# A change to a kernel

A Trainium2 kernel in raw Bass. Each change is traced through the code before it is run; then its result is given, and at the end why.

## The inputs

From the reference program:

~~~python
kernel_name = 'mk_flamingo_gated_d1_seqx_r4_3d3011'
~~~

The reference program's inputs, by name, type and shape:

~~~text
x: float32 [4, 512, 512]
ctx_1024: float32 [4, 512, 256]
g_xattn: float32 [1]
g_ffn: float32 [1]
L0_xattn_in_proj_w: float32 [512, 256]
L0_xattn_conv_w: float32 [512, 4]
L0_xattn_conv_b: float32 [512]
L0_xattn_x_proj_w: float32 [48, 512]
L0_xattn_dt_proj_w: float32 [512, 16]
L0_xattn_dt_proj_b: float32 [512]
L0_xattn_A_log: float32 [512, 16]
L0_xattn_D: float32 [512]
L0_ffn_Wr: float32 [32, 512]
L0_ffn_U: float32 [32, 512, 16]
L0_ffn_V: float32 [32, 16, 512]
L0_ffn_attr: float32 [32, 32]
L0_ffn_Wa: float32 [1, 32]
~~~

## The kernel

This version passes the check below. Parts that the changes do not touch are left out, as marked.

~~~python
from contextlib import ExitStack
import concourse.bass as bass
from concourse import mybir
ALU = mybir.AluOpType
ACT = mybir.ActivationFunctionType
F32 = mybir.dt.float32
I32 = mybir.dt.int32
U32 = mybir.dt.uint32
P = 128
Q = 4
EPS = 1e-5
GATE_EPS = 1e-8
RING = 12
DECAYS = 3
BANKS = 3
U_RING = 6
POOL_SETS = [[2, 5], [1, 3, 5, 7], [1, 3, 5, 7], [0, 2, 3, 5, 6]]
def flamingo(nc, x, ctx_t, g_xattn, g_ffn, in_w_t, conv_w, conv_b, x_w_t, dt_w_t, dt_b, a_log, d_skip,
             router_t, u_w, v_w, attr_t, attr_w, out):
    B, L, E = x.shape
    DM = ctx_t.shape[1]
    KD = DM // P
    DR = dt_w_t.shape[0]
    NS = a_log.shape[1]
    S = router_t.shape[1]
    R = u_w.shape[1] // S
    AD = attr_t.shape[0]
    TAPS = conv_w.shape[1]
    BROW = 32
    PAIRS = NS // 2
    TILES = B * Q
    BLOCKS = B * Q
    H = L // 2
    PHASE = [(b, k, 0, L) for b in range(B - 1) for k in range(Q)]
    PHASE += [(B - 1, k, c0, H) for c0 in (0, H) for k in range(Q)]
    F = len(PHASE)
    LAST = F - 1
    SPLIT = Q * (B - 1)
    EARLY = TILES - 2
    assert L == E == Q * P and S * R == Q * P and TAPS == 4 and NS == 16
    def rows_ready(T):
        return Q * (T // Q + 1) if T < EARLY else F
    def pool_pairs(b):
        return POOL_SETS[b]
    def pe_pairs(b):
        return [p for p in range(PAIRS) if p not in POOL_SETS[b]]
    def by_act(b, p):
        return b > 0 and p == pe_pairs(b)[-1]
    def on_pool(f, n):
        return n // 2 in POOL_SETS[PHASE[f][0]]
    def on_dve(f, n):
        return f == 0 and n < 2
    PE_TILES = [(f, n) for f in range(F) for n in range(NS) if not on_pool(f, n) and not on_dve(f, n)]
    POOL_TILES = [(f, p) for f in range(F) for p in pool_pairs(PHASE[f][0])]
    DIAGONALS = [(0, p) for p in pe_pairs(0)[1:] + [0]]
# ... lines 56 to 58 left out
    PE_LAST = dict(PE_TILES)
    def position(tile):
        return NS * tile[0] + tile[1]
    def first_phase(b):
        return PHASE.index((b, 0, 0, L if b + 1 < B else H))
    PAIRS_BY_DVE = [(LAST, 7)]
    PAIRS_BY_DVE += [(f, p) for f in range(SPLIT, F) for p in (1, 4)]
    PAIRS_BY_DVE += [(f, 1) for f in range(Q - 1, SPLIT)] + [(f, 5) for f in range(Q - 1, SPLIT, Q)]
    C_BY_DVE = [(f, n) for f in range(F) for n in range(NS) if (f, n // 2) in PAIRS_BY_DVE]
    C_BY_POOL = [(f, p) for f in range(F) for p in range(PAIRS) if (f, p) not in PAIRS_BY_DVE]
# ... lines 69 to 72 left out
    STATS = {}
    for T in range(EARLY):
        STATS.setdefault(rows_ready(T) + (0, 0, 1, 2)[T % Q] if rows_ready(T) < F else rows_ready(T), []).append(T)
    TURN = {}
    def pass_through(kind, i):
        TURN[kind, i] = len(TURN)
    pass_through("b", 0)
    pass_through("du", 0)
    for f in range(F):
        if f:
            pass_through("sz", f - 1)
        if f >= 6:
            pass_through("hug", f - 6)
        if PHASE[f][1] == Q - 1 and f < SPLIT:
            pass_through("b", f // Q + 1)
        if f < LAST:
            pass_through("du", f + 1)
        if Q <= f < EARLY + Q:
            pass_through("h", f - Q)
    for kind, i in [("sz", LAST), ("h", 14), ("h", 15), ("hug", 14), ("hug", 15)]:
        pass_through(kind, i)
    HELD = {11: [0, 1], 12: [2, 3], 13: [4, 5], 14: [6], 15: [7]}
    with ExitStack() as ctx:
        def sb(name, shape, dt=F32):
            return ctx.enter_context(nc.sbuf_tensor(name, shape, dt))
        def psum(name, shape):
            return ctx.enter_context(nc.psum_tensor(name, shape, F32))
        def sem(name):
            return ctx.enter_context(nc.semaphore(name))
        ident = sb("ident", [P, P])
        iota_i = sb("iota_i", [P, S], I32)
        iota_f = sb("iota_f", [P, S])
        eps_c = sb("eps_c", [P, Q])
        minus_half = sb("minus_half", [P, Q])
        minus_one = sb("minus_one", [P, Q])
        table = sb("table", [P, 1])
        a_neg = sb("a_neg", [P, Q, NS])
        cw = sb("cw", [P, Q, TAPS])
        cb = sb("cb", [P, Q])
        dsk = sb("dsk", [P, Q])
        w_small = sb("w_small", [P, Q, BROW + 2 * NS])
        w_in = sb("w_in", [P, KD, E])
        w_dt = sb("w_dt", [DR + 1, E])
        router = sb("router", [P, Q, S])
        u_sb = sb("u_sb", [P, Q, S * R])
        v_sb = sb("v_sb", [P, Q, E])
        wa_sb = sb("wa_sb", [AD, 1])
        aw = sb("aw", [P, S])
        gx = sb("gx", [P, 1])
        gf = sb("gf", [P, 1])
        xs = sb("xs", [P, 2, Q, L])
        cx = sb("cx", [P, KD, L])
        u = sb("u", [P, U_RING, L])
        vsp = sb("vsp", [P, L])
        xd = sb("xd", [BROW + 2 * NS, L])
        one_row = sb("one_row", [BROW + 2 * NS, 1])
# ... lines 129 to 140 left out
        zmv = sb("zmv", [P, Q, 2])
        zv = sb("zv", [P, 2, Q])
        zr = sb("zr", [P, 2, 2, Q])
        zh = sb("zh", [P, L])
# ... lines 145 to 165 left out
        bc_rows = nc.dram_tensor("bc_rows", [B * 2 * NS, L], F32).ap()
        p_s = [psum(f"p_s{i}", [P, L]) for i in range(BANKS)]
        p_y = psum("p_y", [P, Q, P])
        p_v = psum("p_v", [P, E])
# ... lines 170 to 179 left out
        s_x = [[sem(f"x_loaded{i}_{k}") for k in range(Q)] for i in range(2)]
# ... lines 181 to 184 left out
        po_k = sem("pool_constants")
# ... lines 186 to 189 left out
        pe_xd = sem("pe_small_projected")
        pe_dt = sem("pe_dt_projected")
        pe_turn = sem("pe_turned")
# ... lines 193 to 200 left out
        ac_xd = sem("act_small_copied")
# ... lines 202 to 204 left out
        ac_diag = sem("act_diagonals")
        ac_z = sem("act_z")
        ac_skip = sem("act_d_u")
        ac_pre = sem("act_residual_placed")
        ac_h = sem("act_h")
        ac_e = sem("act_exp_scores")
        ac_out = sem("act_out")
        ve_tap = sem("dve_taps")
        ve_dl = sem("dve_delta")
        ve_zs = sem("dve_z_statistics")
        ve_du = sem("dve_du")
        ve_dbu = sem("dve_dbu")
        ve_scan = sem("dve_scanned")
        ve_cs = sem("dve_c_times_state")
        ve_kept = sem("dve_state_kept")
        ve_x2 = sem("dve_gated_y_and_residual")
        ve_fs = sem("dve_residual_statistics")
        ve_top = sem("dve_top")
        ve_g = sem("dve_gates")
        ve_hug = sem("dve_gated_hu")
        po_diag = sem("pool_diagonals")
        po_dbu = sem("pool_dbu")
        po_du = sem("pool_du")
        po_carry = sem("pool_state_carried")
        po_cs = sem("pool_c_times_state")
        po_zs = sem("pool_z_scale")
        po_fs = sem("pool_f_scale")
        bank_open = [p_s[0], p_s[1], p_s[2], p_v, p_f]
        def conv_bank(q):
            return bank_open[q] if q < 5 else p_pr
        def conv_v(q):
            return x2[:, q // Q, q % Q, :] if q < 5 else vsp[:, :]
        def close_place(T, which):
            return c_bc[:, Q * which + T % Q, :]
        def h_of(T):
            return h[:, :] if T < EARLY else close_place(T, 0)
        def ht_of(T):
            return h_t[:, :, :] if T < EARLY else close_place(T, 1).rearrange("p (k m) -> p k m", m=P)
        def hug_of(T):
            return hug[:, :] if T < EARLY else close_place(T, 2)
        def hugt_of(T):
            return hug_t[:, :, :] if T < EARLY else close_place(T, 3).rearrange("p (k m) -> p k m", m=P)
        def ot_of(T):
            return ot[:, :] if T < EARLY else state[:, T % Q, :]
        p_y_rows = p_y[:, :, :].rearrange("p t m -> p (t m)")
        v_close = {14: p_f, 15: p_v}
        hu_close = {14: p_pr, 15: p_s[0]}
        sc_close = {14: p_s[1], 15: p_y_rows}
        turn_close = {15: p_s[2]}
        def v_bank(T):
            return v_close.get(T, p_v)
        def hu_bank(T):
            return hu_close.get(T, p_f)
        def last_bank(cols):
            return p_v if cols.start == 0 else p_pr
        def sc_bank(T):
            return sc_close.get(T, p_f)
        def turn_bank(kind, i):
            if kind in ("h", "hug") and i in turn_close:
                return turn_close[i][:, :].rearrange("p (t m) -> p t m", m=P)
            return p_tr
        def x2_of(T):
            return x2[:, T // Q % 2, T % Q, :]
        def slot(g):
            return state[:, g % RING, :]
        def diagonals_of(p):
            return pair_b[:, p, :].rearrange("p (n t m) -> p n t m", n=2, m=P)
        def rows_of_b(p):
            return pair_b[:, p, :].rearrange("p (n l) -> p n l", n=2)
        def broadcasts_of_b(b, p):
            return sum(p in pool_pairs(a) for a in range(b + 1)) + (p == 0)
        ZOPS = 4
        FOPS = 3
        GOPS = 9
        def wait_for_bank(eng, g):
            if g >= BANKS:
                tile = ((g - BANKS) // NS, (g - BANKS) % NS)
                if tile in kept_by_dve:
                    eng.wait_ge(ve_kept, kept_by_dve[tile] + 1)
                if tile in c_by_dve:
                    eng.wait_ge(ve_cs, c_by_dve[tile] + 1)
                else:
                    eng.wait_ge(ve_scan, g - BANKS + 1)
        def wait_for_du(eng, f):
            if f:
                eng.wait_ge(po_du, f)
            else:
                eng.wait_ge(ve_du, 1)
        block = ctx.enter_context(nc.Block())
        @block.sync
        def _(eng):
            def load_ctx(b):
                eng.dma_start(cx[:, :, :], ctx_t[b].rearrange("(k p) l -> p k l", p=P)).then_inc(s_cx, 16)
            def load_x(b, k):
                eng.dma_start(xs[:, b % 2, k, :], x[b, k * P:(k + 1) * P, :]).then_inc(s_x[b % 2][k], 16)
            def store_bc(b):
                eng.wait_ge(ac_xd, b + 1)
                eng.dma_start(bc_rows[b * 2 * NS:(b + 1) * 2 * NS, :], xd[BROW:BROW + 2 * NS, :]).then_inc(s_cst, 16)
                eng.wait_ge(s_cst, 16 * (b + 1))
            def broadcast(b, row, dest):
                rows = bc_rows[b * 2 * NS + row:b * 2 * NS + row + 2, :].rearrange("a l -> (a l)")
                return eng.dma_start(dest.rearrange("p a l -> p (a l)"), rows.partition_broadcast(P))
            def broadcast_b(b, p):
                if b:
                    before = first_phase(b) - 1
                    if p in pool_pairs(b - 1):
                        eng.wait_ge(po_dbu, by_pool[before, p] + 1)
                    else:
                        eng.wait_ge(pe_dbu, by_pe[before, 2 * p + 1] + 1)
                broadcast(b, 2 * p, rows_of_b(p)).then_inc(s_bbc[p], 16)
            def broadcast_c(b, p):
                if b:
                    before = first_phase(b) - 1
                    if (before, p) in c_by_pool:
                        eng.wait_ge(po_cs, c_by_pool[before, p] + 1)
                    else:
                        eng.wait_ge(ve_cs, c_by_dve[before, 2 * p + 1] + 1)
                broadcast(b, NS + 2 * p, c_bc[:, 2 * p:2 * p + 2, :]).then_inc(s_cbc[p], 16)
            def store_out(T):
                eng.wait_ge(ac_out, T + 1)
                if T < TILES - 1:
                    eng.dma_start(out_rows[T * P:(T + 1) * P, :], ot_of(T)).then_inc(s_out, 16)
                else:
                    eng.dma_start(out_rows[T * P:(T + 1) * P, 0:H], ot_of(T)[:, 0:H]).then_inc(s_out, 16)
                    eng.wait_ge(ac_out, T + 2)
                    eng.dma_start(out_rows[T * P:(T + 1) * P, H:E], ot_of(T)[:, H:E]).then_inc(s_out, 16)
            by_rows = in_w_t.rearrange("(k p) e -> p k e", p=P)
# ... lines 332 to 388 left out
                    for j in range(Q):
                        load_x(b + 1, j)
                if turning:
                    for p in range(4, PAIRS):
                        broadcast_c(b + 1, p)
            for T in range(EARLY, TILES):
                store_out(T)
            eng.wait_ge(s_out, 16 * (TILES + 1))
        @block.gpsimd
        def _(eng):
            eng.memset(w_small[:, :, DR:BROW], 0.0).then_inc(po_k, 1)
            eng.memset(ident[:, :], 0.0).then_inc(po_k, 1)
            eng.memset(one_row[:, :], 0.0).then_inc(po_k, 1)
            eng.memset(eps_c[:, :], EPS).then_inc(po_k, 1)
            eng.memset(minus_half[:, :], -0.5).then_inc(po_k, 1)
            eng.memset(minus_one[:, :], -1.0).then_inc(po_k, 1)
            eng.iota(iota_i[:, :], [[1, S]], base=0, channel_multiplier=0).then_inc(po_k, 1)
            eng.wait_ge(po_k, 7)
            eng.affine_select(out=ident[:, :], in_=ident[:, :], compare_op=ALU.not_equal, fill=1.0, base=0,
                              pattern=[[-1, P]], channel_multiplier=1).then_inc(po_k, 1)
            eng.affine_select(out=one_row[:, :], in_=one_row[:, :], compare_op=ALU.not_equal, fill=1.0, base=-DR,
                              pattern=[[0, 1]], channel_multiplier=1).then_inc(po_k, 1)
            def diagonals(b, i):
                p = pe_pairs(b)[i]
                if by_act(b, p):
                    return
                if (b, p) == (0, 0):
                    eng.wait_ge(ve_dbu, 2)
                if i == 0 or b == 0:
                    eng.wait_ge(ac_turn, TURN["b", b] + 1)
                if b:
                    before = first_phase(b) - 1
                    if p in pool_pairs(b - 1):
                        eng.wait_ge(po_dbu, by_pool[before, p] + 1)
                    else:
                        eng.wait_ge(pe_dbu, by_pe[before, 2 * p + 1] + 1)
                rows = b_t[:, 2 * p:2 * p + 2, :].rearrange("p n t -> p (n t)")
                eng.affine_select(out=diagonals_of(p).rearrange("p n t m -> p (n t) m"),
                                  in_=rows.unsqueeze(2).to_broadcast([P, 2 * Q, P]),
                                  compare_op=ALU.is_equal, fill=0.0, base=0, pattern=[[0, 2 * Q], [-1, P]],
                                  channel_multiplier=1).then_inc(po_diag, 1)
            def times_u(f):
                b, k, c0, w = PHASE[f]
                eng.wait_ge(ve_dl, f + 1)
                eng.wait_ge(pe_turn, TURN["du", f - 1] + 1)
                eng.wait_ge(po_dbu, by_pool[f, pool_pairs(b)[0]])
                if f == 1:
                    eng.wait_ge(ve_dbu, 2)
                eng.tensor_tensor(du[:, 0:w], delta[:, f % 2, 0:w], u[:, (Q * b + k) % U_RING, c0:c0 + w],
                                  ALU.mult).then_inc(po_du, 1)
            def times_b(f, p):
                b, k, c0, w = PHASE[f]
# ... lines 441 to 450 left out
                eng.tensor_tensor(dbu[:, i % 2, :, 0:w], du[:, 0:w].unsqueeze(1).to_broadcast([P, 2, w]),
                                  rows_of_b(p)[:, :, c0:c0 + w], ALU.mult).then_inc(po_dbu, 1)
            def times_c(f, p):
                b, k, c0, w = PHASE[f]
                if (f, p) not in c_by_pool:
                    return
                g = NS * f + 2 * p
                eng.wait_ge(ve_scan, g + 2)
                if k == 0:
                    eng.wait_ge(s_cbc[p], 16 * (b + 1))
                pair = state[:, g % RING:g % RING + 2, 0:w]
                if c0 + w < L:
                    eng.tensor_copy(carry[:, k, 2 * p:2 * p + 2], pair[:, :, w - 1]).then_inc(po_carry, 1)
                    eng.wait_ge(po_carry, kept_by_pool[f, p] + 1)
                eng.tensor_tensor(pair, pair, c_bc[:, 2 * p:2 * p + 2, c0:c0 + w], ALU.mult).then_inc(po_cs, 1)
            def scale_of_z(b):
                eng.wait_ge(ve_zs, 2 * Q * (b + 1))
                if b >= 2:
                    eng.wait_ge(ac_z, Q * (b - 1))
                eng.tensor_tensor(zv[:, 0, :], zmv[:, :, 1], eps_c[:, :], ALU.add).then_inc(po_zs, 1)
                eng.wait_ge(po_zs, ZOPS * b + 1)
                eng.tensor_tensor(zr[:, b % 2, 0, :], zv[:, 0, :], minus_half[:, :], ALU.pow).then_inc(po_zs, 1)
                eng.wait_ge(po_zs, ZOPS * b + 2)
                eng.tensor_tensor(zv[:, 1, :], zr[:, b % 2, 0, :], minus_one[:, :], ALU.mult).then_inc(po_zs, 1)
                eng.wait_ge(po_zs, ZOPS * b + 3)
                eng.tensor_tensor(zr[:, b % 2, 1, :], zmv[:, :, 0], zv[:, 1, :], ALU.mult).then_inc(po_zs, 1)
            def scale_of_f(T):
                i = T % Q
                eng.wait_ge(ve_fs, FOPS * T + 3)
                if T >= Q:
                    eng.wait_ge(ac_h, T - Q + 1)
                eng.tensor_tensor(fr[:, i, 0:1], fmv[:, i, 1:2], minus_half[:, 0:1], ALU.pow).then_inc(po_fs, 1)
                eng.wait_ge(po_fs, 2 * T + 1)
                eng.tensor_scalar(fr[:, i, 1:2], fmv[:, i, 0:1], fr[:, i, 0:1], -1.0, ALU.mult, ALU.mult).then_inc(po_fs, 1)
            scale_of_z(0)
            diagonals(0, 1)
            diagonals(0, 2)
            times_b(0, pool_pairs(0)[0])
            for i in range(3, len(pe_pairs(0))):
                diagonals(0, i)
            for f in range(F):
# ... lines 492 to 496 left out
                five = len(pairs) == 5
                next_first = f < LAST and (PHASE[f + 1][0] != b or many)
                times_c(f, 0)
                if f == 0:
# ... lines 501 to 550 left out
        def _(eng):
            def in_projection(q):
                b, e = q // Q, q % Q
                eng.wait_ge(s_cx, 16 * (b + 1))
                if q == 1:
                    eng.wait_ge(s_rest, 16)
                if q >= 5:
                    eng.wait_ge(ve_dl, q - 3)
                for k in range(KD):
                    mm = eng.matmul(conv_bank(q)[:, :], w_in[:, k, e * P:(e + 1) * P], cx[:, k, :],
                                    start=(k == 0), stop=(k == KD - 1))
                mm.then_inc(pe_in, 1)
            def small_projection(b, blocks):
                for k in blocks:
                    eng.wait_ge(ac_u, Q * b + Q if b else k + 1)
                    mm = eng.matmul(p_pr[0:BROW + 2 * NS, :], w_small[:, k, :], u[:, (Q * b + k) % U_RING, :],
                                    start=(k == 0), stop=(k == Q - 1))
                if Q - 1 in blocks:
                    mm.then_inc(pe_xd, 1)
            def dt_projection(f):
                b, e, c0, w = PHASE[f]
                eng.wait_ge(ac_xd, b + 1)
                if f:
                    eng.wait_ge(ve_dl, f)
                if f > 1:
                    eng.wait_ge(ve_tap, 3 * min(f + Q, BLOCKS))
                eng.matmul(p_pr[:, 0:w], w_dt[:, e * P:(e + 1) * P], xd[0:DR + 1, c0:c0 + w],
                           start=True, stop=True).then_inc(pe_dt, 1)
            def bank_free(kind, i):
                if kind in ("h", "hug") and i in turn_close:
                    if kind == "hug":
                        eng.wait_ge(ac_turn, TURN["h", i] + 1)
                    else:
                        eng.wait_ge(ve_scan, NS * F)
                elif kind == "hug" and i == EARLY:
                    eng.wait_ge(ac_turn, TURN["h", i] + 1)
                elif TURN[kind, i]:
                    eng.wait_ge(ac_turn, TURN[kind, i])
            def turn_b(b):
                eng.wait_ge(ac_xd, b + 1)
                bank_free("b", b)
                for t in range(Q):
                    mm = eng.transpose(p_tr[:, t, 0:NS], xd[BROW:BROW + NS, t * P:(t + 1) * P],
                                       ident[BROW:BROW + NS, BROW:BROW + NS])
                mm.then_inc(pe_turn, 1)
            def turn(kind, i, source, blocks=Q):
                bank_free(kind, i)
                for k in range(blocks):
                    mm = eng.transpose(turn_bank(kind, i)[:, k, :], source[:, k * P:(k + 1) * P], ident[:, :])
                mm.then_inc(pe_turn, 1)
            def turn_du(f):
                wait_for_du(eng, f)
                turn("du", f, du[:, :], PHASE[f][3] // P)
            def turn_sz(f):
                eng.wait_ge(ac_z, f + 1)
                turn("sz", f, zh[:, :], PHASE[f][3] // P)
            def turn_h(T):
                eng.wait_ge(ac_h, T + 1)
                turn("h", T, h_of(T))
            def turn_gated(T):
                eng.wait_ge(ve_hug, T + 1)
                turn("hug", T, hug_of(T))
            def make_dbu(f, n):
                b, k, c0, w = PHASE[f]
                g = NS * f + n
                if (f, n - 1) not in by_pe and (f, n - 2) not in by_pe:
                    eng.wait_ge(ac_turn, TURN["du", f] + 1)
                if b == 0 and n == 0:
                    eng.wait_ge(po_diag, DIAGONALS.index((0, 0)) + 1)
                elif by_act(b, n // 2):
# ... lines 621 to 629 left out
            def skip(f):
                eng.wait_ge(ac_skip, f + 1)
                if f:
                    eng.wait_ge(ve_x2, 2 * f)
                else:
                    eng.wait_ge(ac_k, 4)
                for t in range(PHASE[f][3] // P):
                    mm = eng.matmul(p_y[:, t, :], skipped[:, t * P:(t + 1) * P], ident[:, :], is_transpose=True,
                                    start=(t == 0), stop=False)
                mm.then_inc(pe_skip, 1)
            def add_y(f, n):
                if (f, n) in c_by_dve:
                    eng.wait_ge(ve_cs, c_by_dve[f, n] + 1)
                else:
                    eng.wait_ge(po_cs, c_by_pool[f, n // 2] + 1)
                blocks = PHASE[f][3] // P
                for t in range(blocks):
                    mm = eng.matmul(p_y[:, t, :], slot(NS * f + n)[:, t * P:(t + 1) * P], ident[:, :], is_transpose=True,
                                    start=False, stop=(n == NS - 1 and t == blocks - 1))
                mm.then_inc(pe_y, 1)
            def scores(T):
                eng.wait_ge(ac_turn, TURN["h", T] + 1)
                if T and T < EARLY:
                    eng.wait_ge(ve_hug, T)
                if T == EARLY:
                    eng.wait_ge(ve_scan, NS * F)
                if T > EARLY:
                    eng.wait_ge(ve_x2, 2 * F)
                for k in range(Q):
                    mm = eng.matmul(sc_bank(T)[:, 0:S], ht_of(T)[:, k, :], router[:, k, :], start=(k == 0), stop=(k == Q - 1))
                mm.then_inc(pe_sc, 1)
            def times_u_weights(T, blocks):
                if 0 in blocks:
                    if T < EARLY:
                        eng.wait_ge(ve_g, GOPS * (T + 1))
                    else:
                        eng.wait_ge(ve_hug, EARLY)
                        eng.wait_ge(ac_turn, TURN["h", T] + 1)
                for k in blocks:
                    mm = eng.matmul(hu_bank(T)[:, :], ht_of(T)[:, k, :], u_sb[:, k, :], start=(k == 0), stop=(k == Q - 1))
                if Q - 1 in blocks:
                    mm.then_inc(pe_hu, 1)
            def times_v(T, blocks):
                if 0 in blocks:
                    eng.wait_ge(ac_pre, T + 1)
                    eng.wait_ge(ac_turn, TURN["hug", T] + 1)
                for k in blocks:
                    mm = eng.matmul(v_bank(T)[:, :], hugt_of(T)[:, k, :], v_sb[:, k, :], start=False, stop=(k == Q - 1),
                                    skip_group_check=True)
                if Q - 1 in blocks:
                    mm.then_inc(pe_v, 1)
            def times_v_last(T, cols):
                eng.wait_ge(ac_pre, T + 1 if cols.start == 0 else T + 2)
                eng.wait_ge(ac_turn, TURN["hug", T] + 1)
                for k in range(Q):
                    mm = eng.matmul(last_bank(cols)[:, cols], hugt_of(T)[:, k, :], v_sb[:, k, cols], start=False,
                                    stop=(k == Q - 1), skip_group_check=True)
                mm.then_inc(pe_v, 1)
# ... lines 688 to 690 left out
            eng.wait_ge(s_second, 16 * 6)
            eng.wait_ge(po_k, 9)
            small_projection(0, range(Q))
            dt_projection(0)
# ... lines 695 to 774 left out
        def _(eng):
            def conv_first(q):
                eng.wait_ge(pe_in, q + 1)
                if q >= 5:
                    eng.wait_ge(ve_dl, q - 3)
                eng.activation(conv_v(q), conv_bank(q)[:, :], ACT.Identity, bias=cb[:, q % Q:q % Q + 1],
                               scale=cw[:, q % Q, TAPS - 1:TAPS]).then_inc(ac_cv, 1)
            def silu_u(q):
                eng.wait_ge(ve_tap, 3 * q + 3)
                if q >= U_RING:
                    eng.wait_ge(ac_skip, q - U_RING + 1)
                    eng.wait_ge(ve_dl, q - U_RING + 1)
                eng.activation(u[:, q % U_RING, :], conv_v(q), ACT.Silu).then_inc(ac_u, 1)
            def copy_small(b):
                eng.wait_ge(pe_xd, b + 1)
                if b:
                    eng.wait_ge(pe_dt, Q * b)
                    eng.wait_ge(s_cst, 16 * b)
                    eng.wait_ge(pe_turn, TURN["b", b - 1] + 1)
                eng.activation(xd[:, :], p_pr[0:BROW + 2 * NS, :], ACT.Identity, bias=one_row[:, :]).then_inc(ac_xd, 1)
            def softplus(f, part):
                w = PHASE[f][3]
                sp = vsp[:, 0:w]
# ... lines 798 to 804 left out
                elif part == 1:
                    eng.wait_ge(ac_sp, 3 * f + 1)
                    eng.activation(sp, sp, ACT.Exp, scale=-1.0).then_inc(ac_sp, 1)
                else:
                    eng.wait_ge(ac_sp, 3 * f + 2)
                    eng.activation(sp, sp, ACT.Ln, bias=1.0).then_inc(ac_sp, 1)
            def copy_turn(kind, i, dest, scale=1.0):
                eng.wait_ge(pe_turn, TURN[kind, i] + 1)
                blocks = PHASE[i][3] // P if kind in ("du", "sz") else Q
                bank = turn_bank(kind, i)
                eng.activation(dest, bank[:, :, 0:NS] if kind == "b" else bank[:, 0:blocks, :], ACT.Copy,
                               scale=scale).then_inc(ac_turn, 1)
            def copy_b(b):
                if b:
                    if b > 1:
                        eng.wait_ge(ac_diag, 2 * Q * (b - 1))
                    eng.wait_ge(po_diag, DIAGONALS.index((b, pe_pairs(b)[0])))
                copy_turn("b", b, b_t[:, :, :].rearrange("p n t -> p t n"))
            def copy_du(f):
                if f >= 2:
                    eng.wait_ge(pe_dbu, by_pe[f - 2, PE_LAST[f - 2]] + 1)
                copy_turn("du", f, du_t[:, f % 2, 0:PHASE[f][3] // P, :])
            def diagonals(b, part):
                p = pe_pairs(b)[-1]
                n = 2 * p + part // 2
                if part == 0:
                    before = first_phase(b) - 1
                    eng.wait_ge(ac_turn, TURN["b", b] + 1)
                    if p in pool_pairs(b - 1):
                        eng.wait_ge(po_dbu, by_pool[before, p] + 1)
                    else:
                        eng.wait_ge(pe_dbu, by_pe[before, 2 * p + 1] + 1)
                for t in range(part % 2 * 2, part % 2 * 2 + 2):
                    eng.activation(diagonals_of(p)[:, n % 2, t, :], ident[:, :], ACT.Copy,
                                   scale=b_t[:, n, t:t + 1]).then_inc(ac_diag, 1)
            def decay(f, n):
                b, k, c0, w = PHASE[f]
# ... lines 842 to 847 left out
                else:
# ... lines 849 to 851 left out
                    to = da[:, i % DECAYS, 0:w]
                eng.activation(to, delta[:, f % 2, 0:w], ACT.Exp, scale=a_neg[:, k, n:n + 1]).then_inc(ac_da, 1)
            def skip(f):
                b, k, c0, w = PHASE[f]
                if f:
                    eng.wait_ge(pe_skip, f)
                eng.activation(skipped[:, 0:w], u[:, (Q * b + k) % U_RING, c0:c0 + w], ACT.Copy,
                               scale=dsk[:, k:k + 1]).then_inc(ac_skip, 1)
            def silu_z(f):
                b, k, c0, w = PHASE[f]
                eng.wait_ge(po_zs, ZOPS * (b + 1))
                eng.wait_ge(s_x[b % 2][k], 16 * (b // 2 + 1))
                if f:
                    eng.wait_ge(pe_turn, TURN["sz", f - 1] + 1)
                eng.activation(zh[:, 0:w], xs[:, b % 2, k, c0:c0 + w], ACT.Silu, bias=zr[:, b % 2, 1, k:k + 1],
                               scale=zr[:, b % 2, 0, k:k + 1]).then_inc(ac_z, 1)
            def copy_sz(f):
                if f:
                    eng.wait_ge(ve_x2, 2 * f)
                eng.wait_ge(ac_k, 2)
                copy_turn("sz", f, sz_t[:, 0:PHASE[f][3] // P, :], gx[:, :])
            def normed(T):
                eng.wait_ge(po_fs, 2 * T + 2)
                if T and T < EARLY:
                    eng.wait_ge(pe_turn, TURN["h", T - 1] + 1)
                if T == EARLY:
                    eng.wait_ge(po_cs, len(C_BY_POOL))
                    eng.wait_ge(ve_cs, len(C_BY_DVE))
                eng.activation(h_of(T), x2_of(T), ACT.Identity, bias=fr[:, T % Q, 1:2],
                               scale=fr[:, T % Q, 0:1]).then_inc(ac_h, 1)
            def place_residual(T):
                if T < EARLY:
                    eng.wait_ge(ac_out, T)
                else:
                    eng.wait_ge(ve_x2, 2 * F)
                eng.activation(v_bank(T)[:, :], x2_of(T), ACT.Copy).then_inc(ac_pre, 1)
            def place_residual_last(T, cols):
                if cols.start == 0:
                    eng.wait_ge(ac_out, EARLY)
                else:
                    eng.wait_ge(ve_hug, EARLY + 1)
                eng.activation(last_bank(cols)[:, cols], x2_of(T)[:, cols], ACT.Copy).then_inc(ac_pre, 1)
            def copy_h(T):
                if T and T < EARLY:
                    eng.wait_ge(pe_hu, T)
                copy_turn("h", T, ht_of(T))
            def exp_scores(T):
                eng.wait_ge(ve_top, 3 * T + 3)
                if T >= Q:
                    eng.wait_ge(ve_g, GOPS * (T - Q + 1))
                eng.activation(sc_bank(T)[:, S:2 * S], sc_bank(T)[:, 0:S], ACT.Exp, bias=nmx[:, T % Q:T % Q + 1],
                               accum_out=z_sum[:, T % Q:T % Q + 1]).then_inc(ac_e, 1)
            def copy_gated(T):
                if T and T < EARLY:
                    eng.wait_ge(pe_v, T)
                copy_turn("hug", T, hugt_of(T))
            def copy_out(T):
                eng.wait_ge(pe_v, T + 1)
                if T and T < EARLY:
                    eng.wait_ge(s_out, 16 * T)
                if T == EARLY:
                    eng.wait_ge(pe_y, NS * F)
                eng.activation(ot_of(T), v_bank(T)[:, :], ACT.Copy).then_inc(ac_out, 1)
            def copy_out_last(T, cols):
                eng.wait_ge(pe_v, T + 1 if cols.start == 0 else T + 2)
                eng.activation(ot_of(T)[:, cols], last_bank(cols)[:, cols], ACT.Copy).then_inc(ac_out, 1)
            eng.wait_ge(po_k, 6)
            eng.activation(table[:, :], minus_half[:, 0:1], ACT.Silu)
            eng.wait_ge(s_conv, 32)
# ... lines 921 to 927 left out
            eng.wait_ge(s_w, 16 * 5)
            eng.activation(gx[:, :], gx[:, :], ACT.Tanh).then_inc(ac_k, 1)
            eng.activation(gf[:, :], gf[:, :], ACT.Tanh).then_inc(ac_k, 1)
            eng.wait_ge(po_k, 9)
            copy_small(0)
            softplus(0, 0)
# ... lines 934 to 937 left out
            for f in range(F):
# ... lines 939 to 942 left out
                for n in range(NS):
# ... lines 944 to 951 left out
                    if f == 0 and n == 4:
                        eng.wait_ge(pe_k, 1)
                        eng.activation(aw[:, :], p_y_rows[:, 0:S], ACT.Exp, scale=-1.0).then_inc(ac_k, 1)
                    if n == 0 and mid >= 0:
                        normed(mid)
                    if n == 2 and mid >= 0:
                        copy_h(mid)
                    if n == 3:
                        if f:
                            copy_sz(f - 1)
                        if tail >= 0 and f < LAST:
                            place_residual(tail)
                    if n == 5:
# ... lines 965 to 967 left out
                            copy_small(b + 1)
                    if n == 6 and mid >= 0:
                        exp_scores(mid)
                    ahead = 7 if turning else 6
                    if f < LAST and ahead <= n < ahead + 3:
                        softplus(f + 1, n - ahead)
                    if n == 9:
                        skip(f)
                    if n == 10:
                        if tail >= 0 and f < LAST:
                            copy_out(tail)
                        if turning:
                            copy_b(b + 1)
                    if n == 12 and f + 5 < BLOCKS:
                        conv_first(f + 5)
                    if n == 15:
                        if f < LAST:
                            copy_du(f + 1)
                        silu_z(f)
                        if f + 5 < BLOCKS:
                            silu_u(f + 5)
            copy_sz(LAST)
            place_residual(13)
            normed(14)
            copy_h(14)
            normed(15)
            copy_h(15)
            exp_scores(14)
            copy_out(13)
            place_residual(14)
            place_residual_last(15, slice(0, H))
            exp_scores(15)
            copy_gated(14)
            place_residual_last(15, slice(H, E))
# ... lines 1002 to 1006 left out
        def _(eng):
            def tap(q, s):
                if s == 1:
                    eng.wait_ge(ac_cv, q + 1)
                else:
                    eng.wait_ge(ve_tap, 3 * q + s - 1)
                eng.scalar_tensor_tensor(out=conv_v(q)[:, s:], in0=conv_bank(q)[:, 0:L - s],
                                         scalar=cw[:, q % Q, TAPS - 1 - s:TAPS - s], in1=conv_v(q)[:, s:],
                                         op0=ALU.mult, op1=ALU.add).then_inc(ve_tap, 1)
            def combine(f):
                w = PHASE[f][3]
                eng.wait_ge(ac_sp, 3 * f + 3)
                if f >= 2:
                    eng.wait_ge(ac_da, NS * (f - 1))
                    wait_for_du(eng, f - 2)
                eng.scalar_tensor_tensor(out=delta[:, f % 2, 0:w], in0=p_pr[:, 0:w], scalar=0.0, in1=vsp[:, 0:w],
                                         op0=ALU.max, op1=ALU.add).then_inc(ve_dl, 1)
            def z_statistics(q):
                b, k = q // Q, q % Q
                eng.wait_ge(s_x[b % 2][k], 16 * (b // 2 + 1))
                if q:
                    eng.wait_ge(ve_zs, 2 * q)
                eng.bn_stats(zst[:, :], xs[:, b % 2, k, :]).then_inc(ve_zs, 1)
                eng.wait_ge(ve_zs, 2 * q + 1)
                if b:
                    eng.wait_ge(po_zs, ZOPS * b)
                eng.bn_aggr(zmv[:, k, :], zst[:, :]).then_inc(ve_zs, 1)
            def scan(f, n):
                b, k, c0, w = PHASE[f]
# ... lines 1036 to 1054 left out
                if c0:
# ... lines 1056 to 1059 left out
                    first = carry[:, k, n:n + 1]
                eng.tensor_tensor_scan(scanned, decayed, added, first, ALU.mult, ALU.add).then_inc(ve_scan, 1)
            def first_dbu(n):
                if n == 0:
                    eng.wait_ge(s_bbc[0], 16)
                eng.tensor_tensor(dbu[:, 1, n, :], du[:, :], rows_of_b(0)[:, n, :], ALU.mult).then_inc(ve_dbu, 1)
            def times_c(f, n):
                b, k, c0, w = PHASE[f]
                g = NS * f + n
                eng.wait_ge(ve_scan, g + 1)
                if k == 0:
                    eng.wait_ge(s_cbc[n // 2], 16 * (b + 1))
                if g >= RING:
                    eng.wait_ge(pe_y, g - RING + 1)
                scanned = p_s[g % BANKS][:, 0:w]
                if (f, n) in kept_by_dve:
                    eng.tensor_copy(carry[:, k, n:n + 1], scanned[:, w - 1:w]).then_inc(ve_kept, 1)
                eng.tensor_tensor(slot(g)[:, 0:w], scanned, c_bc[:, n, c0:c0 + w], ALU.mult).then_inc(ve_cs, 1)
            def gate_y(f, part):
                b, k, c0, w = PHASE[f]
                cols, rows, blocks = slice(k * P, (k + 1) * P), slice(c0 // P, (c0 + w) // P), slice(0, w // P)
                if part == 0:
                    eng.wait_ge(pe_y, NS * (f + 1))
                    eng.wait_ge(ac_turn, TURN["sz", f] + 1)
                    eng.tensor_tensor(p_y[:, blocks, :], p_y[:, blocks, :], sz_t[:, blocks, :], ALU.mult).then_inc(ve_x2, 1)
                else:
                    eng.wait_ge(ve_x2, 2 * f + 1)
                    if b >= 2:
                        eng.wait_ge(ac_pre, Q * (b - 1))
                    if k == 0:
                        for j in range(Q):
                            eng.wait_ge(s_x[b % 2][j], 16 * (b // 2 + 1))
                    eng.tensor_tensor(x2[:, b % 2, rows, cols], p_y[:, blocks, :], xs[:, b % 2, rows, cols],
                                      ALU.add).then_inc(ve_x2, 1)
            def f_statistics(T, part):
                i = T % Q
                if part == 0:
                    eng.wait_ge(ve_x2, 2 * rows_ready(T))
                    eng.bn_stats(fst[:, i, :], x2_of(T)).then_inc(ve_fs, 1)
                elif part == 1:
                    eng.wait_ge(ve_fs, FOPS * T + 1)
                    if T >= Q:
                        eng.wait_ge(po_fs, 2 * (T - Q) + 2)
                    eng.bn_aggr(fmv[:, i, :], fst[:, i, :]).then_inc(ve_fs, 1)
                else:
                    eng.wait_ge(ve_fs, FOPS * T + 2)
                    eng.tensor_scalar(fmv[:, i, 1:2], fmv[:, i, 1:2], EPS, None, ALU.add).then_inc(ve_fs, 1)
            def best_two(T, part):
                sc = sc_bank(T)[:, 0:S]
                i = T % Q
                if part == 0:
                    eng.wait_ge(pe_sc, T + 1)
                    eng.max(top[:, i, :], sc).then_inc(ve_top, 1)
                else:
                    eng.wait_ge(ve_top, 3 * T + 1)
                    if T >= Q:
                        eng.wait_ge(ac_e, T - Q + 1)
                    eng.tensor_scalar(nmx[:, i:i + 1], top[:, i, 0:1], -1.0, None, ALU.mult).then_inc(ve_top, 1)
                    eng.max_index(top_i[:, i, :], top[:, i, :], sc).then_inc(ve_top, 1)
            def gates(T, part):
                i = T % Q
                bank, a = sc_bank(T), ga[:, i, :]
                ex, e1, em = bank[:, S:2 * S], bank[:, 2 * S:3 * S], bank[:, 3 * S:4 * S]
                made = lambda n: eng.wait_ge(ve_g, GOPS * T + n)
                if part == 0:
                    eng.wait_ge(ac_e, T + 1)
                    eng.wait_ge(ve_top, 3 * T + 3)
                    eng.scalar_tensor_tensor(out=e1, in0=iota_f[:, :], scalar=top_i[:, i, 0:1], in1=ex,
                                             op0=ALU.is_equal, op1=ALU.mult).then_inc(ve_g, 1)
                    eng.scalar_tensor_tensor(out=e2[:, i, :], in0=iota_f[:, :], scalar=top_i[:, i, 1:2], in1=ex,
                                             op0=ALU.is_equal, op1=ALU.mult).then_inc(ve_g, 1)
                elif part == 1:
                    made(2)
                    eng.scalar_tensor_tensor(out=em, in0=e1, scalar=1.0, in1=e2[:, i, :], op0=ALU.mult,
                                             op1=ALU.add, accum_out=a[:, 0:1]).then_inc(ve_g, 1)
                elif part == 2:
                    made(3)
                    eng.tensor_scalar(a[:, 1:2], z_sum[:, i:i + 1], GATE_EPS, a[:, 0:1], ALU.mult, ALU.add).then_inc(ve_g, 1)
                    eng.scalar_tensor_tensor(out=gsc[:, i, :], in0=em, scalar=1.0, in1=aw[:, :], op0=ALU.mult,
                                             op1=ALU.mult, accum_out=a[:, 3:4]).then_inc(ve_g, 1)
                    made(4)
                    eng.reciprocal(a[:, 2:3], a[:, 1:2]).then_inc(ve_g, 1)
                elif part == 3:
                    made(6)
                    eng.tensor_scalar(a[:, 4:5], a[:, 3:4], a[:, 2:3], 0.2, ALU.mult, ALU.mult).then_inc(ve_g, 1)
                elif part == 4:
                    made(7)
                    eng.tensor_scalar(a[:, 5:6], a[:, 4:5], 0.9, a[:, 2:3], ALU.add, ALU.mult).then_inc(ve_g, 1)
                else:
                    made(8)
                    eng.tensor_scalar(gw[:, i, :], em, a[:, 5:6], gf[:, :], ALU.mult, ALU.mult).then_inc(ve_g, 1)
            def gate_hu(T):
                eng.wait_ge(pe_hu, T + 1)
                eng.wait_ge(ve_g, GOPS * (T + 1))
                if T and T < EARLY:
                    eng.wait_ge(pe_turn, TURN["hug", T - 1] + 1)
                if T == 0:
                    eng.wait_ge(pe_k, 1)
                eng.tensor_tensor(hug_of(T).rearrange("p (s r) -> p s r", r=R),
                                  hu_bank(T)[:, :].rearrange("p (s r) -> p s r", r=R),
                                  gw[:, T % Q, :].unsqueeze(2).to_broadcast([P, S, R]), ALU.mult).then_inc(ve_hug, 1)
            eng.wait_ge(s_conv, 32)
            def taps(q):
                for s in range(1, TAPS):
                    tap(q, s)
# ... lines 1165 to 1167 left out
            eng.tensor_copy(wa_wide, wa_sb[:, :].to_broadcast([AD, P])).then_inc(ve_k, 1)
            eng.wait_ge(po_k, 9)
            eng.tensor_copy(iota_f[:, :], iota_i[:, :])
            eng.wait_ge(ac_k, 1)
            eng.tensor_scalar(a_neg[:, :, :], a_neg[:, :, :], -1.0, None, ALU.mult).then_inc(ve_k, 1)
            for q in range(Q):
                z_statistics(q)
            combine(0)
            eng.wait_ge(ve_dl, 1)
            eng.tensor_tensor(du[:, :], delta[:, 0, :], u[:, 0, :], ALU.mult).then_inc(ve_du, 1)
            eng.wait_ge(ve_du, 1)
            first_dbu(0)
            first_dbu(1)
            for f in range(F):
                mid = f - 5 if f - 5 < EARLY else -1
                for n in range(NS):
# ... lines 1184 to 1186 left out
                    if f == 0 and n == 7:
                        eng.wait_ge(ac_k, 4)
                        eng.tensor_scalar(aw[:, :], aw[:, :], 1.0, None, ALU.add).then_inc(ve_k, 1)
                        eng.wait_ge(ve_k, 3)
                        eng.reciprocal(aw[:, :], aw[:, :]).then_inc(ve_k, 1)
# ... lines 1192 to 1220 left out
                    if n == 11:
                        if stats:
                            f_statistics(stats[0], 2)
                        if f + 5 < BLOCKS:
                            tap(f + 5, 2)
                    if n == 12 and f + 5 < BLOCKS:
                        tap(f + 5, 3)
                    if n == 13:
                        if mid >= 0:
                            gate_hu(mid)
                        for T in stats[1:]:
                            f_statistics(T, 0)
                    if n == 14:
                        for T in stats[1:]:
                            f_statistics(T, 1)
                        for T in stats[1:]:
                            f_statistics(T, 2)
                    if (f, n) in c_by_dve:
                        times_c(f, n)
            gate_y(LAST, 0)
            gate_y(LAST, 1)
            for part in range(3):
                f_statistics(14, part)
            f_statistics(15, 0)
            f_statistics(15, 1)
            f_statistics(15, 2)
            for part in range(2):
                best_two(14, part)
            for part in range(6):
                gates(14, part)
            for part in range(2):
                best_two(15, part)
            gate_hu(14)
            for part in range(6):
                gates(15, part)
            gate_hu(15)
def kernel(**inputs):
# ... lines 1258 to 1284 left out
    for name, a in arrays.items():
        a = _np.ascontiguousarray(a)
        maps[f"in_{name}"] = a
        args.append(nc.dram_tensor(f"in_{name}", a.shape, _mybir.dt.from_np(a.dtype), kind="ExternalInput").ap())
    args.append(nc.dram_tensor("out_0", given["x"].shape, _mybir.dt.float32, kind="ExternalOutput").ap())
# ... lines 1290 to 1293 left out
~~~

## The check

Each version is built for the chip and then run in the instruction-level simulator with its race detector on. The run must end, and the outputs must be finite and agree with the reference within bounds. A version can fail by a data race, a semaphore race, a deadlock, NaN or inf, wrong values, a read of memory that it has not written, or a refusal by the build. The simulator fills memory that was never written with NaN and refuses most reads of bytes that still belong to an earlier tile.

## Change 1, to the kernel above

~~~diff
--- before.py
+++ after.py
@@ -104,6 +104,8 @@
         iota_f = sb("iota_f", [P, S])
         eps_c = sb("eps_c", [P, Q])
         minus_half = sb("minus_half", [P, Q])
+        half = sb("half", [P, Q])
+        one = sb("one", [P, Q])
         minus_one = sb("minus_one", [P, Q])
         table = sb("table", [P, 1])
         a_neg = sb("a_neg", [P, Q, NS])
@@ -217,6 +219,7 @@
         ve_scan = sem("dve_scanned")
         ve_cs = sem("dve_c_times_state")
         ve_kept = sem("dve_state_kept")
+        ve_sz = sem("dve_silu_z")
         ve_x2 = sem("dve_gated_y_and_residual")
         ve_fs = sem("dve_residual_statistics")
         ve_top = sem("dve_top")
@@ -273,7 +276,7 @@
             return pair_b[:, p, :].rearrange("p (n l) -> p n l", n=2)
         def broadcasts_of_b(b, p):
             return sum(p in pool_pairs(a) for a in range(b + 1)) + (p == 0)
-        ZOPS = 4
+        ZOPS = 5
         FOPS = 3
         GOPS = 9
         def wait_for_bank(eng, g):
@@ -401,9 +404,11 @@
             eng.memset(one_row[:, :], 0.0).then_inc(po_k, 1)
             eng.memset(eps_c[:, :], EPS).then_inc(po_k, 1)
             eng.memset(minus_half[:, :], -0.5).then_inc(po_k, 1)
+            eng.memset(half[:, :], 0.5).then_inc(po_k, 1)
+            eng.memset(one[:, :], 1.0).then_inc(po_k, 1)
             eng.memset(minus_one[:, :], -1.0).then_inc(po_k, 1)
             eng.iota(iota_i[:, :], [[1, S]], base=0, channel_multiplier=0).then_inc(po_k, 1)
-            eng.wait_ge(po_k, 7)
+            eng.wait_ge(po_k, 9)
             eng.affine_select(out=ident[:, :], in_=ident[:, :], compare_op=ALU.not_equal, fill=1.0, base=0,
                               pattern=[[-1, P]], channel_multiplier=1).then_inc(po_k, 1)
             eng.affine_select(out=one_row[:, :], in_=one_row[:, :], compare_op=ALU.not_equal, fill=1.0, base=-DR,
@@ -469,11 +474,13 @@
                     eng.wait_ge(ac_z, Q * (b - 1))
                 eng.tensor_tensor(zv[:, 0, :], zmv[:, :, 1], eps_c[:, :], ALU.add).then_inc(po_zs, 1)
                 eng.wait_ge(po_zs, ZOPS * b + 1)
-                eng.tensor_tensor(zr[:, b % 2, 0, :], zv[:, 0, :], minus_half[:, :], ALU.pow).then_inc(po_zs, 1)
+                eng.tensor_tensor(zv[:, 1, :], zv[:, 0, :], minus_half[:, :], ALU.pow).then_inc(po_zs, 1)
                 eng.wait_ge(po_zs, ZOPS * b + 2)
-                eng.tensor_tensor(zv[:, 1, :], zr[:, b % 2, 0, :], minus_one[:, :], ALU.mult).then_inc(po_zs, 1)
-                eng.wait_ge(po_zs, ZOPS * b + 3)
-                eng.tensor_tensor(zr[:, b % 2, 1, :], zmv[:, :, 0], zv[:, 1, :], ALU.mult).then_inc(po_zs, 1)
+                plus, minus = (one, minus_one) if b + 1 < B else (half, minus_half)
+                eng.tensor_tensor(zr[:, b % 2, 0, :], zv[:, 1, :], plus[:, :], ALU.mult).then_inc(po_zs, 1)
+                eng.tensor_tensor(zv[:, 0, :], zv[:, 1, :], minus[:, :], ALU.mult).then_inc(po_zs, 1)
+                eng.wait_ge(po_zs, ZOPS * b + 4)
+                eng.tensor_tensor(zr[:, b % 2, 1, :], zmv[:, :, 0], zv[:, 0, :], ALU.mult).then_inc(po_zs, 1)
             def scale_of_f(T):
                 i = T % Q
                 eng.wait_ge(ve_fs, FOPS * T + 3)
@@ -602,7 +609,10 @@
                 wait_for_du(eng, f)
                 turn("du", f, du[:, :], PHASE[f][3] // P)
             def turn_sz(f):
-                eng.wait_ge(ac_z, f + 1)
+                if f < SPLIT:
+                    eng.wait_ge(ac_z, f + 1)
+                else:
+                    eng.wait_ge(ve_sz, f - SPLIT + 1)
                 turn("sz", f, zh[:, :], PHASE[f][3] // P)
             def turn_h(T):
                 eng.wait_ge(ac_h, T + 1)
@@ -865,6 +875,21 @@
                     eng.wait_ge(pe_turn, TURN["sz", f - 1] + 1)
                 eng.activation(zh[:, 0:w], xs[:, b % 2, k, c0:c0 + w], ACT.Silu, bias=zr[:, b % 2, 1, k:k + 1],
                                scale=zr[:, b % 2, 0, k:k + 1]).then_inc(ac_z, 1)
+            def z_part(f, part):
+                b, k, c0, w = PHASE[f]
+                source = xs[:, b % 2, k, c0:c0 + w]
+                if part == 0:
+                    eng.wait_ge(po_zs, ZOPS * (b + 1))
+                    eng.wait_ge(s_x[b % 2][k], 16 * (b // 2 + 1))
+                    if f:
+                        eng.wait_ge(pe_turn, TURN["sz", f - 1] + 1)
+                    eng.activation(zh[:, 0:w], source, ACT.Identity, bias=zr[:, b % 2, 1, k:k + 1],
+                                   scale=zr[:, b % 2, 0, k:k + 1]).then_inc(ac_z, 1)
+                else:
+                    if f >= 6:
+                        eng.wait_ge(ac_out, f - 5 if f < LAST else f - 6)
+                    eng.activation(p_v[:, 0:w], source, ACT.Tanh, bias=zr[:, b % 2, 1, k:k + 1],
+                                   scale=zr[:, b % 2, 0, k:k + 1]).then_inc(ac_z, 1)
             def copy_sz(f):
                 if f:
                     eng.wait_ge(ve_x2, 2 * f)
@@ -881,7 +906,9 @@
                                scale=fr[:, T % Q, 0:1]).then_inc(ac_h, 1)
             def place_residual(T):
                 if T < EARLY:
-                    eng.wait_ge(ac_out, T)
+                    f = T + 6 if T + 7 < F else F
+                    if f > SPLIT:
+                        eng.wait_ge(ve_sz, f - SPLIT)
                 else:
                     eng.wait_ge(ve_x2, 2 * F)
                 eng.activation(v_bank(T)[:, :], x2_of(T), ACT.Copy).then_inc(ac_pre, 1)
@@ -980,10 +1007,15 @@
                             copy_b(b + 1)
                     if n == 12 and f + 5 < BLOCKS:
                         conv_first(f + 5)
+                    if n == 13 and f >= SPLIT:
+                        z_part(f, 0)
+                    if n == 14 and f >= SPLIT:
+                        z_part(f, 1)
                     if n == 15:
                         if f < LAST:
                             copy_du(f + 1)
-                        silu_z(f)
+                        if f < SPLIT:
+                            silu_z(f)
                         if f + 5 < BLOCKS:
                             silu_u(f + 5)
             copy_sz(LAST)
@@ -1075,6 +1107,11 @@
                 if (f, n) in kept_by_dve:
                     eng.tensor_copy(carry[:, k, n:n + 1], scanned[:, w - 1:w]).then_inc(ve_kept, 1)
                 eng.tensor_tensor(slot(g)[:, 0:w], scanned, c_bc[:, n, c0:c0 + w], ALU.mult).then_inc(ve_cs, 1)
+            def silu_z(f):
+                w = PHASE[f][3]
+                eng.wait_ge(ac_z, SPLIT + 2 * (f - SPLIT) + 2)
+                eng.scalar_tensor_tensor(out=zh[:, 0:w], in0=p_v[:, 0:w], scalar=1.0, in1=zh[:, 0:w], op0=ALU.add,
+                                         op1=ALU.mult).then_inc(ve_sz, 1)
             def gate_y(f, part):
                 b, k, c0, w = PHASE[f]
                 cols, rows, blocks = slice(k * P, (k + 1) * P), slice(c0 // P, (c0 + w) // P), slice(0, w // P)
@@ -1233,6 +1270,8 @@
                     if n == 14:
                         for T in stats[1:]:
                             f_statistics(T, 1)
+                        if f >= SPLIT:
+                            silu_z(f)
                         for T in stats[1:]:
                             f_statistics(T, 2)
                     if (f, n) in c_by_dve:
~~~

### Trace

1. The hunks in order:
 - Two SBUF tensors `half` and `one`, each [P, Q].
 - A semaphore `ve_sz`.
 - `ZOPS` 4 to 5.
 - Pool start: two more memsets incrementing `po_k`; the Pool's own wait goes 7 to 9.
 - `scale_of_z`: five ops over `zv` and `zr`, with `half`/`minus_half` for the last batch.
 - PE `turn_sz`: waits on `ve_sz` from `SPLIT` on.
 - ACT `z_part`: Identity to `zh`, then Tanh to PSUM `p_v`.
 - `place_residual`: the `ac_out` wait is replaced by one on `ve_sz`.
 - ACT loop: `z_part` at n = 13 and 14, and `silu_z` only for f < SPLIT.
 - DVE `silu_z`: (`p_v` + 1) * `zh` to `zh`, incrementing `ve_sz`, called at n = 14.

2. Constants. Four pool sets and "14"/"15" as the last tiles give B = 4, TILES = 16, EARLY = 14, SPLIT = 12. PHASE has 12 + 8 = 20 entries, so F = 20 and LAST = 19. The new SBUF is 32 bytes per partition, too small to total.

3. The `po_k` sequence after the change: `w_small` 1, `ident` 2, `one_row` 3, `eps_c` 4, `minus_half` 5, `half` 6, `one` 7, `minus_one` 8, iota 9, `affine_select` on `ident` 10, `affine_select` on `one_row` 11. Before, the iota was 7 and the two selects were 8 and 9. Pool's own `wait_ge(po_k, 9)` covers both memsets that the selects read in place.

4. Who else waits on `po_k`? ACT's `eng.wait_ge(po_k, 6)` precedes a read of `minus_half`, number 5, so it is covered. DVE's `eng.wait_ge(po_k, 9)` precedes `eng.tensor_copy(iota_f[:, :], iota_i[:, :])`; the iota is number 9, so it is covered exactly.

5. ACT's second wait is `eng.wait_ge(po_k, 9)`, then `copy_small(0)`, whose activation has `bias=one_row[:, :]`. No hunk touches this wait. In the old code 9 meant that the select on `one_row` had finished. Now 9 means only that the iota has finished, while increments 10 and 11 are still to come. Does another edge order the select before this read?
 `copy_small(0)` waits for `pe_xd` >= 1. That comes from PE's `small_projection(0, range(Q))`, behind `s_second`, `po_k` >= 9 and `ac_u`. `ac_u` comes from `silu_u`, behind `ve_tap`, behind `ac_cv`, behind `pe_in`, behind DMA semaphores. None of these printed edges contains a Pool increment later than `po_k` 9.
 The first Pool semaphores after the selects are `po_zs` in `scale_of_z(0)` and `po_diag`. The first printed ACT wait on `po_zs` is in `silu_z(0)` at n = 15, and `po_diag` is reached by PE in `make_dbu`; both follow `copy_small(0)`. So the write of `one_row` (fill 1.0 at row DR) and ACT's read of it are unordered. Lines 921 to 927 of ACT are left out and not guessed at.

6. The same question for `ident`, now complete at 10. PE waits `po_k` >= 9, then `turn_b(0)` transposes with `ident[BROW:BROW + NS, BROW:BROW + NS]`. Its extra wait is `ac_xd` >= 1, posted by `copy_small(0)`, which carries no edge from the select either. `bank_free("b", 0)` has TURN 0 and adds no wait. This is a second unordered pair. The Trainium skill's architecture overview says that engines run in parallel and synchronize only through semaphores, so distance in time does not order either pair.

7. Would the values come out wrong? The selects follow nine short Pool instructions, while `copy_small(0)` follows weight loads and four convolution blocks. The bytes would probably be right in time, and the fault would be the missing ordering rather than a value.

8. `scale_of_z`. Offsets for batch b: op 1 posts 5b+1; op 2 waits for it and writes `zv[:, 1, :]`; ops 3 and 4 run after 5b+2; op 5 waits 5b+4. Op 4 overwrites `zv[:, 0, :]`, which op 2 has finished reading. Could op 1 of the next batch overwrite `zv[:, 0, :]` under op 5? `ve_zs` >= 8(b+1) includes `bn_aggr`, which waits `po_zs` >= `ZOPS * b`, meaning that op 5 of the former batch is done. It closes. For b = 3 the scale and bias are halved, so `zh` = z/2, tanh(z/2) lands in `p_v`, and (tanh + 1) * z/2 equals SiLU(z).

9. `ac_z` counts. Phases 0 to 11 give 12, then two per phase. DVE waits 12 + 2(f-12) + 2: f = 12 gives 14, f = 19 gives 28, which match. `scale_of_z(3)` waits `ac_z` >= 8, still from the single-count phases. `ve_sz` for `turn_sz`: f = 12 waits 1, f = 19 waits 8.

10. `p_v` ownership. Tanh at f = 12 waits `ac_out` >= 7, which is `copy_out(6)`, issued at n = 10 of that phase if the tail is f - 6. At f = 18 it waits 13, `copy_out(12)`; at f = 19 it also waits 13, as no tail is copied then. `place_residual(7)` at f = 13 waits `ve_sz` >= 1, so DVE has finished with Tanh's output. T = 12 at f = 18 waits 6, and T = 13 after the loop takes f = 20 and waits 8. For f <= 12 the removed `ac_out` wait leaves `copy_out(T-1)` and `place_residual(T)` both on ACT, which the Trainium skill's PSUM page calls strict FIFO; that text does not promise completion before the next start, but the elements are read ahead of a later stream over the same bank. This is a lesser doubt.

11. `zh`. `z_part(f, 0)` waits `pe_turn` for the turn of f-1, itself after `ve_sz`. DVE reads and writes `zh` in place after `ac_z`, and PE reads it after `ve_sz`. Operands: one PSUM and one SBUF input on DVE, fp32, with SBUF output; legal. ACT writes fp32 to PSUM; legal.

12. Deadlock? DVE at n = 14 needs ACT's `z_part(f, 1)`, which follows ACT's decays up to about 14 and `pe_turn` of f-1. Neither printed wait needs DVE's `silu_z(f)`. No cycle is visible; the bodies of `scan` and `decay` are partly left out.

13. Weighing. The SiLU rewrite itself holds. The certain fault on the printed lines is the stale threshold 9 on ACT and PE: `copy_small(0)` reads `one_row` and `turn_b(0)` reads `ident` with nothing ordering Pool's two `affine_select` writes before them. The `one_row` pair is met first. The forecast is a data race at start-up, with left-out lines or a detector that looks only at overlap in time as the ways out.

Verdict before the run: it fails with a data race (chance of passing: 13 in 100).

### Result

The version failed with a data race.

~~~text
RaceCondition: Single-core race (core 0)
READ(one_row) without proper synchronization with prior op WRITE(one_row) which is Pool instruction #16, but this READ is only synchronized with Pool instructions through #14.
Prior Instruction I-241 :  PL TensorScalarAffineSelect out=[dt.float32@one_row_set:[[1, 64], [1, 1]]] in=[R[Pool_val_1065353216_242], dt.float32@one_row_set:[[1, 64], [1, 1]]] base=-16 pattern=[[0, 1]] channel_multiplier=1 compare_op=AluOpType.not_equal fill_value=nan  update:S[pool_constants]++1
Current Instruction I-4144 : ACT Activation wait:S[pe_small_projected]>=1 out=[dt.float32@xd_set:[[512, 64], [1, 512]]] in=[dt.float32@p_pr_set:[[512, 64], [1, 512]], dt.float32@one_row_set:[[1, 64], [1, 1]], 1, 0] func=ActivationFunctionType.Identity  update:S[act_small_copied]++1
~~~

## Trying a fix

Step 5 found it: ACT's read of `one_row` is synchronized through Pool #14, the iota posting 9, while the select is #16, posting 11. ACT must wait for 11; PE needs the same for `ident`, step 6's pair. DVE's 9 still covers `iota_i`.

~~~diff
--- before.py
+++ after.py
@@ -700,5 +700,5 @@
                 in_projection(q)
             eng.wait_ge(s_second, 16 * 6)
-            eng.wait_ge(po_k, 9)
+            eng.wait_ge(po_k, 11)
             small_projection(0, range(Q))
             dt_projection(0)
@@ -956,5 +956,5 @@
             eng.activation(gx[:, :], gx[:, :], ACT.Tanh).then_inc(ac_k, 1)
             eng.activation(gf[:, :], gf[:, :], ACT.Tanh).then_inc(ac_k, 1)
-            eng.wait_ge(po_k, 9)
+            eng.wait_ge(po_k, 11)
             copy_small(0)
             softplus(0, 0)
~~~

A count of 11 needs both selects, so ACT's `one_row` read and PE's `ident` reads follow their writes. Pool waits for neither engine before posting 11, so no cycle arises. The lesser doubt on `p_v` in step 10 closes too: `copy_sz` precedes `place_residual` and waits for a turn that follows `silu_z`, issued after `copy_out`. What remains is a later fault that the first race hid, or a `po_k` wait in left-out lines. Chance of passing: 86 in 100.

The patched version passed the check.

The pass confirms that the two raised waits close the reported race with the rest of the change kept; the patched version was not run on a chip. This cures the fault: each of the two raised waits again covers the selects it covered before the change. The try's "PE needs the same for `ident`" is too strong. After PE's wait the next calls are `small_projection(0, range(Q))`, which does not read `ident`, and `dt_projection(0)`, which waits for the `ac_xd` that `copy_small(0)` posts. With ACT at 11, PE's later reads of `ident` therefore follow both selects already. PE at 11 alone would likewise order `copy_small(0)`, which waits for `pe_xd`. The second hunk restores the old meaning of its wait and does no harm; neither hunk was run alone. The forecast's account of `p_v` rests partly on the left-out definition of `tail`.

## Why change 1 failed

The rule is from the Trainium skill's architecture overview: engines run in parallel and synchronize only through semaphores, and unsynchronized access to the same memory is a real hazard. Before the change, 9 was the last setup count and so covered both selects. A chip is exposed too: if the read came first, row DR would miss its 1.0. Whether timing would hide it was not run.

The trace in hindsight. The forecast was right, and step 5 decided it. The message does not name step 6's `ident` pair, which stays likely rather than certain because the place of `turn_b(0)` is left out; the patched version orders it as well. Step 7's view that the bytes would be right in time is a guess, not run.

Step 11 says that the turn of f-1 is "itself after `ve_sz`". That holds from f = 13 on. At f = 12 the turn is that of phase 11, and `if f < SPLIT:` makes it wait for `ac_z`; `zh` is still protected.

Step 10's doubt about the removed `ac_out` wait need not rest on reading ahead of a later stream. If, as is likely, `place_residual(T)` runs in phase T + 6, then up to f = 12 the `copy_sz(f - 1)` before it waits for a turn that follows `silu_z(f - 1)`, which ACT issues after `copy_out(T - 1)`. Step 12's lack of a cycle rested partly on left-out lines. The patched version keeps all these lines and passed.

To carry over. When a change inserts instructions that increment a shared setup semaphore, recount every wait on it on every engine, including waits outside the diff, and check that each reader still follows the write it needs, through that threshold or through another chain of waits.
